# Start-up of the key/value projection: context loading, duplication of the last 64 context columns, and order of the first four key tiles

A Trainium2 kernel in raw Bass, reviewed for correctness before it was run.

## The reference

~~~python
import numpy as np
import jax
import jax.numpy as jnp
def _softmax(x, axis=-1):
    return jax.nn.softmax(x, axis=axis)
def _gelu(x):
    return jax.nn.gelu(x, approximate=True)
def _silu(x):
    return jax.nn.silu(x)
def _sigmoid(x):
    return jax.nn.sigmoid(x)
def _layernorm(x, axis=-1, eps=1e-05):
    m = jnp.mean(x, axis=axis, keepdims=True)
    v = jnp.var(x, axis=axis, keepdims=True)
    return (x - m) / jnp.sqrt(v + eps)
def _scatter_add(tgt, idx, src, axis=0):
    return tgt.at[idx].add(src)
def _segment_sum(src, seg, n):
    return jax.ops.segment_sum(src, seg, n)
kernel_name = 'mk_xattn_ffn_d2_seqx_r4_1ad2f1'
def setup_inputs(seed: int=0):
    np.random.seed(seed)
    _w = jnp.asarray
    def _rec_inputs():
        import jax
        import jax.numpy as jnp
        _rk = jax.random.key(seed)
        x = 7.22e-05 + 1 * jax.random.normal(jax.random.fold_in(_rk, 1), (32, 256, 256), jnp.float32)
        _lenS = 256 - jax.random.randint(jax.random.fold_in(_rk, 7), (32,), 0, max(1, 256 // 4) + 1, jnp.int32)
        _lenS2 = 77 - jax.random.randint(jax.random.fold_in(_rk, 8), (32,), 0, max(1, 77 // 4) + 1, jnp.int32)
        _ctx_768P = jax.random.normal(jax.random.fold_in(_rk, 11), (32, 16, 192), jnp.float32)
        _ctx_768c = jax.random.dirichlet(jax.random.fold_in(_rk, 511), 0.3 * jnp.ones((16,), jnp.float32), (32, 77))
        _ctx_768t = jnp.einsum('bsk,bkd->bsd', _ctx_768c, _ctx_768P)
        _ctx_768t = _ctx_768t * jax.lax.rsqrt(jnp.mean(jnp.square(_ctx_768t)) + 1e-12) * 0.953939
        ctx_768 = 2.09791e-05 + 1.00001 * (_ctx_768t + 0.3 * jax.random.normal(jax.random.fold_in(_rk, 611), (32, 77, 192), jnp.float32))
        return (x, ctx_768)
    x, ctx_768 = _rec_inputs()
    def _L0_xattn_setup():
        import jax, jax.numpy as jnp
        import numpy as np
        HEADS = 16
        DIM_HEAD = 64
        key = jax.random.key(seed)
        ks = jax.random.split(key, 7)
        B, Nq, Dq = (4, 512, 256)
        Nk, Dc = (256, 192)
        inner = HEADS * DIM_HEAD
        sq = 1.0 / np.sqrt(Dq)
        sc = 1.0 / np.sqrt(Dc)
        si = 1.0 / np.sqrt(inner)
        return {'x': jax.random.normal(ks[0], (B, Nq, Dq), dtype=jnp.float32), 'context': jax.random.normal(ks[1], (B, Nk, Dc), dtype=jnp.float32), 'Wq': jax.random.normal(ks[2], (Dq, inner), dtype=jnp.float32) * sq, 'Wk': jax.random.normal(ks[3], (Dc, inner), dtype=jnp.float32) * sc, 'Wv': jax.random.normal(ks[4], (Dc, inner), dtype=jnp.float32) * sc, 'Wo': jax.random.normal(ks[5], (inner, Dq), dtype=jnp.float32) * si, 'bo': jax.random.normal(ks[6], (Dq,), dtype=jnp.float32) * 0.01}
    _L0_xattn_all = _L0_xattn_setup()
    _L0_xattn_in = {k: v for k, v in _L0_xattn_all.items() if k in ('Wq', 'Wk', 'Wv', 'Wo', 'bo')}
    del _L0_xattn_all
    def _L0_ffn_setup():
        import jax, jax.numpy as jnp
        import numpy as np
        DIM = 256
        HIDDEN = 768
        SCALE = 1.0 / 127.0
        def _dequant(w_int, dtype):
            return w_int.astype(dtype) * jnp.asarray(SCALE, dtype)
        key = jax.random.key(seed)
        k_x, k_g, k_u, k_d = jax.random.split(key, 4)
        x = jax.random.normal(k_x, (4, 512, DIM), dtype=jnp.float32)
        w_gate = jax.random.randint(k_g, (HIDDEN, DIM), -127, 128, dtype=jnp.int32)
        w_up = jax.random.randint(k_u, (HIDDEN, DIM), -127, 128, dtype=jnp.int32)
        w_down = jax.random.randint(k_d, (DIM, HIDDEN), -127, 128, dtype=jnp.int32)
        return {'x': x, 'w_gate': w_gate, 'w_up': w_up, 'w_down': w_down}
    _L0_ffn_all = _L0_ffn_setup()
    _L0_ffn_in = {k: v for k, v in _L0_ffn_all.items() if k in ('w_gate', 'w_up', 'w_down')}
    del _L0_ffn_all
    def _L1_xattn_setup():
        import jax, jax.numpy as jnp
        import numpy as np
        HEADS = 16
        DIM_HEAD = 64
        key = jax.random.key(seed)
        ks = jax.random.split(key, 7)
        b, n, m = (2, 512, 256)
        query_dim, context_dim = (256, 192)
        inner = HEADS * DIM_HEAD
        s_q = 1.0 / np.sqrt(query_dim)
        s_c = 1.0 / np.sqrt(context_dim)
        s_i = 1.0 / np.sqrt(inner)
        return {'x': jax.random.normal(ks[0], (b, n, query_dim), jnp.float32), 'context': jax.random.normal(ks[1], (b, m, context_dim), jnp.float32), 'Wq': jax.random.normal(ks[2], (query_dim, inner), jnp.float32) * s_q, 'Wk': jax.random.normal(ks[3], (context_dim, inner), jnp.float32) * s_c, 'Wv': jax.random.normal(ks[4], (context_dim, inner), jnp.float32) * s_c, 'Wo': jax.random.normal(ks[5], (inner, query_dim), jnp.float32) * s_i, 'bo': jax.random.normal(ks[6], (query_dim,), jnp.float32) * 0.01}
    _L1_xattn_all = _L1_xattn_setup()
    _L1_xattn_in = {k: v for k, v in _L1_xattn_all.items() if k in ('Wq', 'Wk', 'Wv', 'Wo', 'bo')}
    del _L1_xattn_all
    def _L1_ffn_setup():
        import jax, jax.numpy as jnp
        import numpy as np
        INT8_MAX = 127.0
        def _absmax_scale(x, axes):
            amax = jnp.max(jnp.abs(x), axis=axes, keepdims=True)
            return jnp.maximum(amax, 1e-12) / INT8_MAX
        key = jax.random.key(seed)
        k1, k2 = jax.random.split(key)
        lhs = jax.random.normal(k1, (4, 2048, 256), dtype=jnp.float32)
        rhs = jax.random.normal(k2, (256, 256), dtype=jnp.float32)
        return {'lhs': lhs, 'rhs': rhs}
    _L1_ffn_all = _L1_ffn_setup()
    _L1_ffn_in = {k: v for k, v in _L1_ffn_all.items() if k in ('rhs',)}
    del _L1_ffn_all
    return {'x': x, 'ctx_768': ctx_768, 'L0_xattn_Wq': _L0_xattn_in['Wq'], 'L0_xattn_Wk': _L0_xattn_in['Wk'], 'L0_xattn_Wv': _L0_xattn_in['Wv'], 'L0_xattn_Wo': _L0_xattn_in['Wo'], 'L0_xattn_bo': _L0_xattn_in['bo'], 'L0_ffn_w_gate': _L0_ffn_in['w_gate'], 'L0_ffn_w_up': _L0_ffn_in['w_up'], 'L0_ffn_w_down': _L0_ffn_in['w_down'], 'L1_xattn_Wq': _L1_xattn_in['Wq'], 'L1_xattn_Wk': _L1_xattn_in['Wk'], 'L1_xattn_Wv': _L1_xattn_in['Wv'], 'L1_xattn_Wo': _L1_xattn_in['Wo'], 'L1_xattn_bo': _L1_xattn_in['bo'], 'L1_ffn_rhs': _L1_ffn_in['rhs']}
def reference(x, ctx_768, L0_xattn_Wq, L0_xattn_Wk, L0_xattn_Wv, L0_xattn_Wo, L0_xattn_bo, L0_ffn_w_gate, L0_ffn_w_up, L0_ffn_w_down, L1_xattn_Wq, L1_xattn_Wk, L1_xattn_Wv, L1_xattn_Wo, L1_xattn_bo, L1_ffn_rhs):
    import jax
    import jax.numpy as jnp
    def _L0_xattn_ref(x, context, Wq, Wk, Wv, Wo, bo):
        import jax, jax.numpy as jnp
        import numpy as np
        HEADS = 16
        DIM_HEAD = 64
        B, Nq, _ = x.shape
        Nk = context.shape[1]
        h, dh = (HEADS, DIM_HEAD)
        q = (x @ Wq).reshape(B, Nq, h, dh)
        k = (context @ Wk).reshape(B, Nk, h, dh)
        v = (context @ Wv).reshape(B, Nk, h, dh)
        scale = 1.0 / jnp.sqrt(jnp.asarray(dh, dtype=x.dtype))
        scores = jnp.einsum('bqhd,bkhd->bhqk', q, k) * scale
        attn = jax.nn.softmax(scores, axis=-1)
        out = jnp.einsum('bhqk,bkhd->bqhd', attn, v).reshape(B, Nq, h * dh)
        return out @ Wo + bo
    def _L0_ffn_ref(x, w_gate, w_up, w_down):
        import jax, jax.numpy as jnp
        import numpy as np
        DIM = 256
        HIDDEN = 768
        SCALE = 1.0 / 127.0
        def _dequant(w_int, dtype):
            return w_int.astype(dtype) * jnp.asarray(SCALE, dtype)
        wg = _dequant(w_gate, x.dtype)
        wu = _dequant(w_up, x.dtype)
        wd = _dequant(w_down, x.dtype)
        gate = jnp.einsum('bsd,hd->bsh', x, wg)
        up = jnp.einsum('bsd,hd->bsh', x, wu)
        h = jax.nn.silu(gate) * up
        return jnp.einsum('bsh,dh->bsd', h, wd)
    def _L1_xattn_ref(x, context, Wq, Wk, Wv, Wo, bo):
        import jax, jax.numpy as jnp
        import numpy as np
        HEADS = 16
        DIM_HEAD = 64
        b, n, _ = x.shape
        h, d = (HEADS, DIM_HEAD)
        scale = d ** (-0.5)
        q = (x @ Wq).reshape(b, n, h, d).transpose(0, 2, 1, 3)
        k = (context @ Wk).reshape(b, -1, h, d).transpose(0, 2, 1, 3)
        v = (context @ Wv).reshape(b, -1, h, d).transpose(0, 2, 1, 3)
        sim = jnp.einsum('bhid,bhjd->bhij', q, k) * scale
        attn = jax.nn.softmax(sim, axis=-1)
        out = jnp.einsum('bhij,bhjd->bhid', attn, v)
        out = out.transpose(0, 2, 1, 3).reshape(b, n, h * d)
        return out @ Wo + bo
    def _L1_ffn_ref(lhs, rhs):
        import jax, jax.numpy as jnp
        import numpy as np
        INT8_MAX = 127.0
        def _absmax_scale(x, axes):
            amax = jnp.max(jnp.abs(x), axis=axes, keepdims=True)
            return jnp.maximum(amax, 1e-12) / INT8_MAX
        lhs_scale = _absmax_scale(lhs, (2,))
        rhs_scale = _absmax_scale(rhs, (0,))
        q_lhs = jnp.clip(jnp.round(lhs / lhs_scale), -INT8_MAX, INT8_MAX).astype(jnp.int8)
        q_rhs = jnp.clip(jnp.round(rhs / rhs_scale), -INT8_MAX, INT8_MAX).astype(jnp.int8)
        acc = jax.lax.dot_general(q_lhs, q_rhs, (((2,), (0,)), ((), ())), preferred_element_type=jnp.int32)
        return acc.astype(jnp.float32) * lhs_scale * rhs_scale
    x = x + _L0_xattn_ref(_layernorm(x, axis=-1), ctx_768, L0_xattn_Wq, L0_xattn_Wk, L0_xattn_Wv, L0_xattn_Wo, L0_xattn_bo)
    x = x + _L0_ffn_ref(_layernorm(x, axis=-1), L0_ffn_w_gate, L0_ffn_w_up, L0_ffn_w_down)
    x = x + _L1_xattn_ref(_layernorm(x, axis=-1), ctx_768, L1_xattn_Wq, L1_xattn_Wk, L1_xattn_Wv, L1_xattn_Wo, L1_xattn_bo)
    x = x + _L1_ffn_ref(_layernorm(x, axis=-1), L1_ffn_rhs)
    return x
_drawn_inputs = setup_inputs
def setup_inputs(seed=0):
    import zlib
    import numpy as np
    out = dict(_drawn_inputs(seed))
    spreads = {}
    factors = {'L0_xattn_bo': 4.286,
     'L1_xattn_Wq': 8.0,
     'L1_xattn_Wk': 8.0,
     'L1_xattn_Wv': 8.0,
     'L1_xattn_Wo': 8.0,
     'L1_xattn_bo': 8.0,
     'L1_ffn_rhs': 3.421}
    for name, (base, spread) in spreads.items():
        noise = np.random.default_rng([zlib.crc32(name.encode()), seed]).standard_normal(out[name].shape)
        drawn = base * np.exp(spread * noise) if base else spread * noise
        out[name] = jnp.asarray(drawn.astype(out[name].dtype))
    for name, factor in factors.items():
        out[name] = (out[name] * factor).astype(out[name].dtype)
    return out
~~~

## The kernel before

This version passed the check below.

Parts that the change does not touch are left out, as marked.

~~~python
from contextlib import ExitStack
import numpy as np
import concourse.bass as bass
from concourse import mybir
ALU = mybir.AluOpType
ACT = mybir.ActivationFunctionType
F32 = mybir.dt.float32
F32R = mybir.dt.float32r
F16 = mybir.dt.float16
I32 = mybir.dt.int32
AX_X = mybir.AxisListType.X
P = 128
HEADS, DH = 16, 64
UNITS = 4
HPU = HEADS // UNITS
PPU = HPU // 2
EPS = 1e-5
INT8_MAX = 127.0
MAGIC = 1.5 * 2.0 ** 23
def xattn_ffn_kernel(nc, x, ctx, wq0, wk0, wv0, wo0, bo0, w_gate, w_up, w_down,
                     wq1, wk1, wv1, wo1, bo1, rhs, out):
    B, NQ, D = x.shape
    NK, DC = ctx.shape[1], ctx.shape[2]
    INNER = HEADS * DH
    HID = w_gate.shape[0]
    QT = NQ // P
    KT = D // P
    MT = INNER // P
    HC = HID // P
    HALF = MT // 2
    DCR = DC - P
    TOK = B * NK
    HB = 4
    HG = HB * NK
    GRP = 2 * HG
    NG = TOK // GRP
    SUB = [(0, P), (P, P), (2 * P, HG - 2 * P)]
    VR = (GRP + P - 1) // P
    SUBV = [(t * P, min(P, GRP - t * P)) for t in range(VR)]
    assert NG * GRP == TOK and DCR == 64 and KT == 2 and QT == 2 and HC == 6
    NB = 2 * B
    G_SCALE = 0.5 / INT8_MAX
    W_UP = 64.0
    Q_DOWN, O_DOWN = DH ** -0.5 / W_UP, 1.0 / W_UP
    H_UP = 0.5
    HID_SCALE = 0.5 * H_UP / INT8_MAX ** 2
    FFN_SCALE = 1.0 / (H_UP * INT8_MAX)
    stack = ExitStack()
    with stack:
        def sb(name, shape, dt, where=stack):
            return where.enter_context(nc.sbuf_tensor(name, shape, dt))
        def sem(name):
            return stack.enter_context(nc.semaphore(name))
        keys_d = [nc.dram_tensor(f"keys_{l}", (P, B, 2, 2, HALF, NK), F16).ap() for l in range(2)]
        vals_d = [nc.dram_tensor(f"vals_{l}", (2, TOK, INNER), F16).ap() for l in range(2)]
        mid_d = nc.dram_tensor("mid_x", (B, NQ, D), F32).ap()
        nrm_d = nc.dram_tensor("mid_n", (B, NQ, D), F32).ap()
# ... lines 58 to 77 left out
        psum = stack.enter_context(nc.psum_tensor("psum", [P, 8, 512], F32))
# ... lines 79 to 85 left out
        SC = psum[:, 0:2, 0:HPU * NK]
        OV = psum[:, 4, :].rearrange("p (a q) -> p a q", q=NQ)
        OA = psum[:, 5, :].rearrange("p (t d) -> p t d", d=D)
        RG = [psum[:, i, :].rearrange("p (a q) -> p a q", q=NQ) for i in (6, 7, 2, 3)]
        FIRST = psum[:, 0, :].rearrange("p (a q) -> p a q", q=NQ)
# ... lines 91 to 99 left out
        r_sp = x_pair[:, 1, 0:P]
        kf_h = [[sb(f"w{k}{i}_h{l}", [P, INNER], F16, early) for l in range(2)] for k in "kv" for i in range(2)]
        kf_l = [[sb(f"w{k}{i}_l{l}", [P, INNER], F16, early) for l in range(2)] for k in "kv" for i in range(2)]
        cx_all = sb("cx", [P, 2 * 3 * 2 * P], F32, early)
        cx = [cx_all[:, i * 6 * P:(i + 1) * 6 * P].rearrange("p (t c) -> p t c", t=3) for i in range(2)]
        cg = cx_all[:, 0:VR * DC].rearrange("p (t c) -> p t c", t=VR)
        cx16 = sb("cx16", [P, 3, VR, P], F16, early)
        ct = [sb(f"ct{i}", [P, 3, VR * P], F16, early) for i in range(2)]
        c0h, c0l, c1 = ([ct[i][:, k, :] for i in range(2)] for k in range(3))
        c1t = sb("c1t", [P, HG], F16, early)
        qo_land = sb("qo_land", [P, 2, INNER], F32, early)
        int_land = sb("int_land", [P, 6, HID], I32, early)
# ... lines 112 to 115 left out
        s_k = [sem(f"s_k{j}") for j in range(8)]
        s_kh = sem("s_kh")
        s_kl = sem("s_kl")
        s_kp = sem("s_kp")
        s_ri = [sem(f"s_ri{i}") for i in range(6)]
# ... lines 121 to 130 left out
        kv_items = []
        for l, (wk, wv) in enumerate(((wk0, wv0), (wk1, wv1))):
            for k, w in ((0, wk), (2, wv)):
                kv_items.append(([(w[0:P, :], 0, P)], kf_h[k][l][:, :], kf_l[k][l][:, :], P))
                kv_items.append(([(w[P:DC, :], 0, DCR), (w[P:DC, :], DCR, DCR)],
                                 kf_h[k + 1][l][:, :], kf_l[k + 1][l][:, :], P))
        kv_raw = 2 * [raw[:, 0, :], raw[:, 1, :], raw_f2[:, 0:INNER], x_pair[:, :, :].rearrange("p i c -> p (i c)")]
        qo_items = []
        for l, (wq, wo) in enumerate(((wq0, wo0), (wq1, wo1))):
            for k in range(2):
                qo_items.append((wq[k * P:(k + 1) * P, :], wq_h[l][:, k, :], wq_l[l][:, k, :], W_UP))
                src = wo[k * 4 * P:(k + 1) * 4 * P, :].rearrange("(t p) d -> p t d", p=P)
                qo_items.append((src, wo_h[l][:, 4 * k:4 * k + 4, :].rearrange("p t d -> p (t d)"),
                                 wo_l[l][:, 4 * k:4 * k + 4, :].rearrange("p t d -> p (t d)"), W_UP))
        turned = []
        for w, wT in ((w_gate, wgT), (w_up, wuT)):
            for a in range(2):
                src = w[a * 3 * P:(a + 1) * 3 * P, :].rearrange("(t p) d -> p t d", p=P)
                turned.append((src, [wT[:, k, a * 3 * P:(a + 1) * 3 * P].rearrange("p (t q) -> p t q", q=P)
                                     for k in range(KT)]))
        for a in range(KT):
            turned.append((w_down[a * P:(a + 1) * P, :], [wdT[:, :, a * P:(a + 1) * P]]))
        NQO, NT = len(qo_items), len(turned)
        qo_raw = 2 * [qo_land[:, 0, :], qo_land[:, 1, :], raw[:, 0, :], raw[:, 1, :]]
        s_cx = [sem(f"s_cx{i}") for i in range(2)]
        s_ct = sem("s_ct")
        s_cg, s_cgh, s_cgl, s_ctd = sem("s_cg"), sem("s_cgh"), sem("s_cgl"), sem("s_ctd")
        s_wd = [sem(f"s_wd{j}") for j in range(6)]
        s_ch = sem("s_ch")
        s_cl = sem("s_cl")
        s_kv = sem("s_kv")
        s_kvh = sem("s_kvh")
        s_kvf = sem("s_kvf")
        s_sk = [sem(f"s_sk{i}") for i in range(2)]
        s_sv = [sem(f"s_sv{t}") for t in range(VR)]
        HALVES = INNER // 512
        KVL = 2 * MT + VR * HALVES
        KVT = 2 * KVL
        RING = 4
        assert KVT % RING == 0
        def kv_tiles():
            for l in range(2):
                for half in range(2):
                    for m in range(MT):
                        yield l, "k", m, half
                for t in range(VR):
                    for hf in range(HALVES):
                        yield l, "v", t, hf
        def kv_bank(j, kind, a):
            if kind == "k":
                return psum[:, 2 + j % RING, 0:HG]
            return psum[0:SUBV[a][1], 2 + j % RING, 0:512]
        def kv_source(j, kind, a):
            o = kv_bank(j, kind, a)
            return o.rearrange("p (b k) -> p b k", k=NK) if kind == "k" else o
        def kv_place(part, kind, a, b):
# ... lines 187 to 209 left out
        def load_keys(sp, g, b, l):
            for a in range(2):
                rows = slice(a * DH, (a + 1) * DH)
                sp.dma_start(kb[g][rows, a].rearrange("p r m k -> p (r m k)"),
                             keys_d[l][rows, b, g].rearrange("p r m k -> p (r m k)")).then_inc(s_kb[g], 16)
        def turn_rows(sp, b, like):
            sp.wait_ge(s_x16l, b)
# ... lines 217 to 234 left out
        def queries(pe, u, l, b, o, halved):
            for a in range(PPU):
                w = slice((u * PPU + a) * P, (u * PPU + a + 1) * P)
                oo = o[:, a, :].rearrange("p (t q) -> p t q", q=P)
                terms = [(ww, part, k) for k in range(KT) for ww, part in
                         ((wq_h[l], 0), (wq_h[l], 1), (wq_l[l], 0))]
                for q, (ww, part, k) in enumerate(terms):
                    last = product(pe, oo, ww[:, k, w], xT[home(b)][:, :, part, k, :], halved, start=(q == 0),
                                   stop=(q == len(terms) - 1))
# ... lines 244 to 265 left out
            for t in range(QT):
                dve.bn_aggr(mv[:, t, :], st[:, t, :]).then_inc(s_done, 1)
            dve.wait_ge(s_done, QT * (b + 1))
            dve.tensor_scalar(ve[:, :], mv[:, :, 1], EPS, None, ALU.add).then_inc(s_var[k], 1)
        def shift(dve, k, mv, rs, count):
            dve.wait_ge(s_inv[k], count)
            dve.scalar_tensor_tensor(out=nmr[k][:, :], in0=mv[:, :, 0], scalar=-1.0, in1=rs[:, :],
                                     op0=ALU.mult, op1=ALU.mult).then_inc(s_nmr[k], 1)
        def low_rows(dve, b):
            dve.wait_ge(s_x16h, b)
            low(dve, x16[:, :, 1, :], xn, x16[:, :, 0, :]).then_inc(s_x16l, 1)
        def inverse(pool, k, ve, rs, count):
            pool.wait_ge(s_var[k], count)
            pool.tensor_tensor(rs[:, :], ve[:, :], half_neg[:, :], ALU.pow).then_inc(s_inv[k], 1)
        CONVERT_AT = {(1, 16): 0, (1, 20): 1, (1, 42): 2, (1, 46): 3, (2, 16): 4, (2, 20): 5}
        QO_AT = {(0, 43): 0, (0, 47): 1, (1, 6): 2, (1, 24): 3, (1, 50): 4, (2, 6): 5, (2, 24): 6, (3, 43): 7}
        QO_LOW_AT = {(i, j + 1): k for (i, j), k in QO_AT.items()}
        WEIGHT_AT = {3: 2, 7: 3, 17: 4, 20: 5}
        WEIGHTS_AFTER = {(1, 0, 2): 0, (1, 0, 3): 1, (1, 1, 4): 2, (2, 0, 0): 3, (2, 0, 3): 5}
        SPLIT_AT = {29: 0, 33: 1}
        with nc.Block() as block:
            @block.sync
            def _(sp):
                def load_half(n):
                    for (t0, rows), t in zip(SUB, range(3)):
                        src = ctx_t[n * HG + t0:n * HG + t0 + rows, :]
                        sp.dma_start(cx[n % 2][0:rows, t, 0:DC], src).then_inc(s_cx[n % 2], 16)
                        sp.dma_start(cx[n % 2][0:rows, t, DC:2 * P], src[:, P:DC]).then_inc(s_cx[n % 2], 16)
                def load_group(g):
                    t1 = (VR - 1) * P
                    src = ctx_t[g * GRP:(g + 1) * GRP, :]
                    sp.dma_start(cg[:, 0:VR - 1, :], src[0:t1, :].rearrange("(t p) c -> p t c", p=P)).then_inc(s_cg, 16)
                    sp.dma_start(cg[0:GRP - t1, VR - 1, :], src[t1:GRP, :]).then_inc(s_cg, 16)
                def turn_group(g):
                    sp.wait_ge(s_cgl, 2 * g)
                    after(sp, s_kv, (g - 1) * KVT)
                    sp.dma_start_transpose(ct[g % 2][:, :, :].rearrange("p r (t q) -> p (r t) q", q=P),
                                           cx16[:, :, :, :].rearrange("p r t c -> p (r t c)")).then_inc(s_ctd, 16)
                def turn_weights(j):
                    sp.wait_ge(s_int, j + 1)
                    dsts = turned[j][1]
                    n = HID // len(dsts)
                    for k, dst in enumerate(dsts):
                        sp.dma_start_transpose(dst, w16[j % 4][:, k * n:(k + 1) * n]).then_inc(s_wd[j], 16)
                def load_item(j):
                    for src, p0, n in kv_items[j][0]:
                        sp.dma_start(kv_raw[j][p0:p0 + n, :], src).then_inc(s_k[j], 16)
                load_item(0)
                load_item(1)
                load_half(0)
                load_half(1)
                for j in range(2, 4):
                    load_item(j)
                for j in range(4, 8):
                    sp.wait_ge(s_kl, j - 3)
                    load_item(j)
                    if j == 5:
                        sp.wait_ge(s_ct, 4)
                        load_group(1)
                for l, bo in enumerate((bo0, bo1)):
                    src = bo.rearrange("(o d) -> o d", o=1).to_broadcast([P, D])
                    sp.dma_start(bo_b[l][:, :], src).then_inc(s_bo, 16)
                def store_keys(i, l, half):
                    sp.wait_ge(s_kvf, RING + i * KVT + l * KVL + (half + 1) * MT)
                    b0 = (2 * i + half) * HB
                    sp.dma_start(keys_d[l][:, b0:b0 + HB].rearrange("p b g r m k -> p (b g r m k)"),
                                 ks[half][:, :, :, :, :, :].rearrange("p b g r m k -> p (b g r m k)")).then_inc(
                                     s_sk[half], 16)
                def store_values(i, l, t):
                    t0, rows = SUBV[t]
                    sp.wait_ge(s_kvf, RING + i * KVT + l * KVL + 2 * MT + (t + 1) * HALVES)
                    for part in range(2):
                        sp.dma_start(vals_d[l][part, i * GRP + t0:i * GRP + t0 + rows, :],
                                     vs[0:rows, part, t, :]).then_inc(s_sv[t], 16)
                for i in range(NG - 1):
                    if 1 <= i:
# ... lines 342 to 369 left out
                sp.wait_ge(s_sk[0], 16)
                load_keys(sp, 0, 0, 0)
                load_keys(sp, 1, 0, 0)
                sp.wait_ge(s_xn, QT * 2)
                load_rows(2)
                turn_rows(sp, 1, 1)
                store_keys(i, 1, 1)
                for t in range(VR - 1):
                    store_values(i, 1, t)
            @block.gpsimd
            def _(pool):
                for t, value in ((ident, 0.0), (ident16, 0.0), (half_neg, -0.5), (eps, EPS)):
                    pool.memset(t[:, :], value).then_inc(s_z, 1)
                pool.wait_ge(s_z, 4)
                for t in (ident, ident16):
                    pool.affine_select(out=t[:, :], in_=t[:, :], compare_op=ALU.not_equal, fill=1.0, base=0,
                                       pattern=[[-1, P]], channel_multiplier=1).then_inc(s_z, 1)
                for done, j in ((0, 6), (3, 7)):
                    _, hi, lo, rows = kv_items[j]
                    pool.wait_ge(s_k[j], 16 * len(kv_items[j][0]))
                    pool.tensor_scalar(kv_raw[j], kv_raw[j], W_UP, None, ALU.mult).then_inc(s_kp, 1)
                    pool.wait_ge(s_kp, done + 1)
                    pool.tensor_copy(hi, kv_raw[j]).then_inc(s_kp, 1)
                    pool.wait_ge(s_kp, done + 2)
                    pool.tensor_tensor(lo, kv_raw[j][0:rows, :], hi[0:rows, :], ALU.subtract).then_inc(s_kp, 1)
                for t in kb:
                    pool.memset(t[:, :, :, :, :], 0.0).then_inc(s_kz, 1)
                for t in p16:
                    pool.memset(t[:, :, :, :, :], 0.0).then_inc(s_kz, 1)
                def load_ints(j):
                    d, src = int_land[:, j, :], turned[j][0]
                    if len(src.shape) == 3:
                        d = d.rearrange("p (t d) -> p t d", d=D)
                    pool.dma_start(d, src).then_inc(s_ri[j], 16)
                def load_qo(k):
                    if k >= 4:
                        pool.wait_ge(s_wl, k - 3)
                    elif k >= 2:
                        pool.wait_ge(s_kl, k + 3)
                    d, src = qo_raw[k], qo_items[k][0]
                    if len(src.shape) == 3:
                        d = d.rearrange("p (t d) -> p t d", d=D)
                    pool.dma_start(d, src).then_inc(s_ro[k], 16)
                def paced(j):
                    pool.wait_ge(s_kvf, RING + j)
                load_qo(0)
                load_qo(1)
# ... lines 417 to 432 left out
            def _(act):
                def kv_high(j):
                    act.wait_ge(s_k[j], 16 * len(kv_items[j][0]))
                    act.activation(kv_items[j][1], kv_raw[j], ACT.Copy, scale=W_UP).then_inc(s_kh, 1)
                def split_half(n):
                    at, par = slice(n % 2 * HG, (n % 2 + 1) * HG), n // 2 % 2
                    act.wait_ge(s_ct, 2 * n + 1)
                    act.activation(c0h[par][:, at], psum[:, 0, 0:HG], ACT.Copy).then_inc(s_ch, 1)
                    act.wait_ge(s_ct, 2 * n + 2)
                    after(act, s_cl, 2 * n)
                    act.activation(c1t[DCR:P, :], psum[DCR:P, 1, 0:HG], ACT.Copy).then_inc(s_ch, 1)
                    act.activation(c1[par][0:DCR, at], psum[0:DCR, 1, 0:HG], ACT.Copy).then_inc(s_ch, 1)
                def split_group(g, part):
                    if part == 0:
                        act.wait_ge(s_cg, 32 * g)
                        after(act, s_ctd, 16 * (g - 1))
                        act.activation(cx16[:, 0, :, :], cg[:, :, 0:P], ACT.Copy).then_inc(s_cgh, 1)
                    else:
                        act.activation(cx16[:, 2, :, 0:DCR], cg[:, :, P:DC], ACT.Copy).then_inc(s_cgh, 1)
                def high_tile(i, j, l, kind, a, b):
                    if kind == "k" and a == 0:
                        after(act, s_sk[b], 16 * (2 * i + l))
                    if kind == "v" and b == 0:
                        after(act, s_sv[a], 32 * (2 * i + l))
                    act.wait_ge(s_kv, i * KVT + j + 1)
                    act.activation(kv_place(0, kind, a, b), kv_source(j, kind, a), ACT.Copy,
                                   scale=O_DOWN).then_inc(s_kvh, 1)
                kv_high(0)
                kv_high(1)
                split_half(0)
                def qo_high(k):
                    _, hi, lo, scale = qo_items[k]
                    act.wait_ge(s_ro[k], 16)
                    act.activation(hi, qo_raw[k], ACT.Copy, scale=scale).then_inc(s_wh, 1)
                for i in range(NG):
                    for j, tile in enumerate(kv_tiles()):
                        high_tile(i, j, *tile)
                        if i == 0 and j == 1:
                            split_half(1)
                        if i == 0 and j in WEIGHT_AT:
                            kv_high(WEIGHT_AT[j])
                        if i < NG - 1 and j in SPLIT_AT:
                            split_group(i + 1, SPLIT_AT[j])
                        if (i, j) in QO_AT:
                            qo_high(QO_AT[i, j])
                        if (i, j) == (NG - 1, 21):
                            act.wait_ge(s_xt, 1)
                            high(act, turned_rows(0, 0),
                                 FIRST.rearrange("p k (t q) -> p t k q", q=P)).then_inc(s_xh, 1)
                        if (i, j) == (NG - 1, 28):
                            act.wait_ge(s_q, 1)
                            high(act, qT_h[0][:, :, :], RG[0], Q_DOWN).then_inc(s_qh, 1)
                        if (i, j) == (NG - 1, 35):
                            act.wait_ge(s_nmr[0], 1)
                            normalise(act, xn, x_in, rs1, 0, s_xn)
                            cast_rows(act, 1)
            @block.vector
            def _(dve):
                def kv_low(j):
                    _, hi, lo, rows = kv_items[j]
                    dve.wait_ge(s_kh, j + 1)
                    dve.scalar_tensor_tensor(out=lo, in0=kv_raw[j][0:rows, :], scalar=W_UP, in1=hi[0:rows, :],
                                             op0=ALU.mult, op1=ALU.subtract).then_inc(s_kl, 1)
                def split_half(n):
                    at, par = slice(n % 2 * HG, (n % 2 + 1) * HG), n // 2 % 2
                    dve.wait_ge(s_ch, 3 * n + 1)
                    dve.tensor_tensor(c0l[par][:, at], psum[:, 0, 0:HG], c0h[par][:, at],
                                      ALU.subtract).then_inc(s_cl, 1)
                    dve.wait_ge(s_ch, 3 * n + 3)
                    dve.tensor_tensor(c1[par][DCR:P, at], psum[DCR:P, 1, 0:HG], c1t[DCR:P, :],
                                      ALU.subtract).then_inc(s_cl, 1)
                def split_group(g, part):
                    dve.wait_ge(s_cgh, 2 * (g - 1) + part + 1)
                    if part == 0:
                        low(dve, cx16[:, 1, :, :], cg[:, :, 0:P], cx16[:, 0, :, :]).then_inc(s_cgl, 1)
                    else:
                        low(dve, cx16[:, 2, :, DCR:P], cg[:, :, P:DC], cx16[:, 2, :, 0:DCR]).then_inc(s_cgl, 1)
                def low_tile(i, j, l, kind, a, b):
                    dve.wait_ge(s_kvh, i * KVT + j + 1)
                    dve.scalar_tensor_tensor(out=kv_place(1, kind, a, b), in0=kv_source(j, kind, a), scalar=O_DOWN,
                                             in1=kv_place(0, kind, a, b), op0=ALU.mult,
                                             op1=ALU.subtract).then_inc(s_kvf, 1)
                kv_low(0)
                kv_low(1)
                split_half(0)
                def convert(j):
                    dve.wait_ge(s_ri[j], 16)
                    if j < 4:
                        dve.wait_ge(s_kp, 3)
                    else:
                        dve.wait_ge(s_wd[j - 4], 16 * len(turned[j - 4][1]))
                    o, i = w16[j % 4], int_land[:, j, :]
                    if len(turned[j][1]) == KT:
                        o = o.rearrange("p (k t q) -> p k t q", k=KT, q=P)
                        i = i.rearrange("p (t k q) -> p k t q", k=KT, q=P)
                        for k in range(KT):
                            last = dve.tensor_copy(o[:, k], i[:, k])
                    else:
                        last = dve.tensor_copy(o, i)
                    last.then_inc(s_int, 1)
                def qo_low(k):
                    _, hi, lo, scale = qo_items[k]
# ... lines 535 to 551 left out
                def round_rhs():
                    dve.wait_ge(s_rq, 5)
                    dve.tensor_scalar(r_q2, r_q, -INT8_MAX, MAGIC, ALU.max, ALU.add).then_inc(s_rq, 1)
                    dve.wait_ge(s_rq, 6)
                    dve.tensor_scalar(r_q, r_q2, MAGIC, None, ALU.subtract).then_inc(s_rq, 1)
                def spread_scale(t):
                    if t == 0:
                        dve.wait_ge(s_rq, 7)
                    else:
                        dve.wait_ge(s_rt, 3)
                    dve.tensor_scalar(r_sp, ident[:, :], 0.0, r_scale[:, t:t + 1], ALU.mult, ALU.add).then_inc(s_rq, 1)
                def place_rhs():
                    dve.wait_ge(s_rt, 2)
                    dve.tensor_copy(rhs_q[:, :, :], psum[:, 1, :].rearrange("p (t d) -> p t d", d=D)).then_inc(s_rq, 1)
                for i in range(NG):
                    for j, tile in enumerate(kv_tiles()):
                        low_tile(i, j, *tile)
                        if i == 0 and j == 1:
                            split_half(1)
                        if i == 0 and j in WEIGHT_AT:
                            kv_low(WEIGHT_AT[j])
                        if i < NG - 1 and j in SPLIT_AT:
                            split_group(i + 1, SPLIT_AT[j])
                        if (i, j) in CONVERT_AT:
                            convert(CONVERT_AT[i, j])
                        if (i, j) in QO_LOW_AT:
                            qo_low(QO_LOW_AT[i, j])
                        if (i, j) == (2, 44):
                            scales_of_rhs()
                        if (i, j) == (2, 46):
                            round_rhs()
                        if (i, j) == (2, 47):
                            spread_scale(0)
                        if (i, j) == (2, 50):
                            spread_scale(1)
# ... lines 587 to 602 left out
                            dve.wait_ge(s_xh, 1)
                            low(dve, turned_rows(0, 1), FIRST.rearrange("p k (t q) -> p t k q", q=P),
                                turned_rows(0, 0)).then_inc(s_xl, 1)
                        if (i, j) == (3, 28):
                            dve.wait_ge(s_qh, 1)
                            low_q(dve, 0, RG[0]).then_inc(s_ql, 1)
                        if (i, j) == (3, 30):
                            dve.wait_ge(s_x, 32)
                            spreads(dve, x_in, st1, s_st)
                            moments(dve, 0, st1, mv1, ve1, s_st, s_mv, 1)
                        if (i, j) == (3, 33):
                            shift(dve, 0, mv1, rs1, 1)
                        if (i, j) == (3, 37):
                            low_rows(dve, 1)
            @block.tensor
            def _(pe):
                def turn_half(n):
                    pe.wait_ge(s_cx[n % 2], 96 * (n // 2 + 1))
                    after(pe, s_cl, 2 * n)
                    for k in range(2):
                        for (t0, rows), t in zip(SUB, range(3)):
                            last = pe.transpose(psum[:, k, t0:t0 + rows], cx[n % 2][0:rows, t, k * P:(k + 1) * P],
                                                ident[0:rows, 0:rows])
                        last.then_inc(s_ct, 1)
                def tile_product(i, j, l, kind, a, b):
                    par = i % 2
                    if l == 0:
                        pe.wait_ge(s_kl, 2 if kind == "k" else 4)
                    else:
                        pe.wait_ge(*((s_kl, 6) if kind == "k" else (s_kp, 6)))
                    if l == 0 and kind == "k" and a == 0:
                        if i == 0:
                            pe.wait_ge(s_cl, 2 * b + 2)
                        elif b == 0:
                            pe.wait_ge(s_ctd, 16 * i)
                    pe.wait_ge(s_kvf, i * KVT + j + 1)
                    o = kv_bank(j, kind, a)
                    h0, l0, h1 = c0h[par], c0l[par], c1[par]
                    if kind == "k":
                        w, ts = slice(a * P, (a + 1) * P), slice(b * HG, (b + 1) * HG)
                        terms = [(kf_h[0][l][:, w], h0[:, ts]), (kf_h[0][l][:, w], l0[:, ts]),
                                 (kf_l[0][l][:, w], h0[:, ts]), (kf_h[1][l][:, w], h1[:, ts]),
                                 (kf_l[1][l][:, w], h1[:, ts])]
                    else:
                        w = slice(b * 512, (b + 1) * 512)
                        ts = slice(SUBV[a][0], SUBV[a][0] + SUBV[a][1])
                        terms = [(h0[:, ts], kf_h[2][l][:, w]), (l0[:, ts], kf_h[2][l][:, w]),
                                 (h0[:, ts], kf_l[2][l][:, w]), (h1[:, ts], kf_h[3][l][:, w]),
                                 (h1[:, ts], kf_l[3][l][:, w])]
                    for q, (lhsT, r) in enumerate(terms):
                        last = pe.matmul(o, lhsT, r, start=(q == 0), stop=(q == len(terms) - 1))
                    last.then_inc(s_kv, 1)
                def turn_rhs():
                    pe.wait_ge(s_rr, 16)
                    pe.wait_ge(s_cl, 4)
                    for t in range(KT):
                        for k in range(KT):
                            last = pe.transpose(psum[:, 0, t * D + k * P:t * D + (k + 1) * P],
                                                rhs_raw[:, k * D + t * P:k * D + (t + 1) * P], ident[:, :])
                    last.then_inc(s_rt, 1)
                def turn_back():
                    pe.wait_ge(s_rq, 7)
                    for k in range(KT):
                        for t in range(KT):
                            last = pe.transpose(psum[:, 1, k * D + t * P:k * D + (t + 1) * P],
                                                r_q[:, t, k * P:(k + 1) * P], ident[:, :])
                    last.then_inc(s_rt, 1)
                def turn_scales(t, steps):
                    pe.wait_ge(s_rq, steps)
                    pe.transpose(psum[:, 0, t * P:(t + 1) * P], r_sp, ident[:, :]).then_inc(s_rt, 1)
                pe.sem_inc(s_kvf, RING)
                pe.wait_ge(s_z, 6)
                turn_half(0)
                for i in range(NG):
                    for j, tile in enumerate(kv_tiles()):
                        tile_product(i, j, *tile)
                        if i == 0 and j == 3:
                            turn_half(1)
                        if (i, j) == (2, 42):
                            turn_rhs()
                        if (i, j) == (2, 49):
                            turn_back()
                            turn_scales(0, 8)
                        if (i, j) == (3, 0):
                            turn_scales(1, 9)
                        if (i, j) == (3, 20):
                            pe.wait_ge(s_rq, 11)
                            pe.wait_ge(s_xn, QT)
                            turn(pe, FIRST, xn).then_inc(s_xt, 1)
                        if (i, j) == (3, 24):
                            pe.wait_ge(s_xl, 1)
                            queries(pe, 0, 0, 0, RG[0], False)
                        if (i, j) == (3, 27):
# ... lines 696 to 751 left out
        FAR = range(-3, 4)
        def layers(h):
            return {d: (h + d) // B if 0 <= h + d < NB else None for d in FAR}
        LOW_DVE = (1, 4)
        LOW_POOL = tuple(c for c in range(HC) if c not in LOW_DVE)
# ... lines 757 to 810 left out
        LOOPS = ((4, B - 4), (B + 4, NB - 4))
# ... lines 812 to 825 left out
        with nc.Block() as block:
            @block.sync
            def _(sp):
# ... lines 829 to 845 left out
                sp.sem_inc(s_ys, 16)
                t0, rows = SUBV[VR - 1]
                for part in range(2):
                    sp.dma_start(vals_d[1][part, (NG - 1) * GRP + t0:(NG - 1) * GRP + t0 + rows, :],
                                 vs[0:rows, part, VR - 1, :]).then_inc(s_sv[VR - 1], 16)
                for half in range(2):
                    sp.wait_ge(s_sk[half], 16 * 2 * NG)
# ... lines 853 to 921 left out
            def _(pe):
                def scores(k, u, t, k_need, halved):
# ... lines 924 to 928 left out
                    for a in range(PPU):
                        o = SC[:, t, a * 2 * NK:(a + 1) * 2 * NK].rearrange("p (a k) -> p a k", k=NK)
                        ts = slice(t * P, (t + 1) * P)
                        for q, (w, part) in enumerate(((qT_h[i], 0), (qT_h[i], 1), (qT_l[i], 0))):
                            last = product(pe, o, w[:, a, ts], kb[u // 2][:, :, part, u % 2 * PPU + a, :], halved,
                                           start=(q == 0), stop=(q == 2))
                    last.then_inc(s_s, 1)
                def project(k, u, l):
                    pe.wait_ge(s_ol, k + 1)
                    for t in range(QT):
                        for a in range(PPU):
                            ts, m = slice(t * P, (t + 1) * P), u * PPU + a
                            for q, (oo, ww) in enumerate(((oT_h[u % 2], wo_h[l]), (oT_l[u % 2], wo_h[l]),
                                                          (oT_h[u % 2], wo_l[l]))):
                                first = u == 0 and t == 0 and a == 0 and q == 0
                                last = product(pe, OA[:, t, :], oo[:, a, ts], ww[:, m, :], l == 0 or u != 1,
                                               start=first, stop=(u == UNITS - 1 and a == PPU - 1 and q == 2),
                                               skip_group_check=True)
                    if u == UNITS - 1:
                        last.then_inc(s_oa, 1)
                def weigh_values(k, u, v_need, p_need):
# ... lines 950 to 952 left out
                    for a in range(PPU):
                        for q, (part, pp) in enumerate(((0, 0), (0, 1), (1, 0))):
                            for b in range(2):
                                hd = 2 * a + b
# ... lines 957 to 960 left out
                def gate_up(c, o):
                    for a, w in ((0, wgT), (1, wuT)):
                        oo = o[:, a, :].rearrange("p (t q) -> p t q", q=P)
                        terms = [(k, part) for k in range(KT) for part in range(2)]
                        for q, (k, part) in enumerate(terms):
                            last = product(pe, oo, w[:, k, c * P:(c + 1) * P], x2T[:, :, part, k, :], True,
                                           start=(q == 0), stop=(q == len(terms) - 1))
                    last.then_inc(s_g, 1)
                def down(t, o):
                    terms = [(c, hh) for c in range(HC) for hh in (hT_h, hT_l)]
                    for q, (c, hh) in enumerate(terms):
                        last = product(pe, o[:, 0, :], hh[:, c, t * P:(t + 1) * P], wdT[:, c, :], True, start=(q == 0),
                                       stop=(q == len(terms) - 1))
# ... lines 974 to 1038 left out
            def _(act):
                def body(h, like, lay, plan):
# ... lines 1041 to 1061 left out
                    for u in range(UNITS):
# ... lines 1063 to 1097 left out
                        if u == 0 and lay[-2] is not None:
                            act.wait_ge(s_nmr[1], h - 1)
                            if lay[-2] == 0 or like == B + 2:
                                after(act, s_x216l, h - 2)
                            normalise(act, x2, x1, rs2, 1, s_x2)
# ... lines 1103 to 1128 left out
            def _(dve):
                def body(h, like, lay, plan):
# ... lines 1131 to 1168 left out
                    for u in range(UNITS):
# ... lines 1170 to 1273 left out
                        if u == 3 and lay[-1] is not None:
                            dve.wait_ge(s_oa, h)
                            dve.wait_ge(s_xb, h)
                            after(dve, s_x2, QT * (h - 1))
                            if lay[-1] == 0 or like == B + 1:
                                after(dve, s_yx, h - 1)
                            dve.scalar_tensor_tensor(out=x1[:, :, :], in0=OA, scalar=O_DOWN, in1=x_res[:, :, :],
# ... lines 1281 to 1338 left out
_INS = ['x', 'ctx_768', 'L0_xattn_Wq', 'L0_xattn_Wk', 'L0_xattn_Wv', 'L0_xattn_Wo', 'L0_xattn_bo',
        'L0_ffn_w_gate', 'L0_ffn_w_up', 'L0_ffn_w_down', 'L1_xattn_Wq', 'L1_xattn_Wk', 'L1_xattn_Wv',
        'L1_xattn_Wo', 'L1_xattn_bo', 'L1_ffn_rhs']
_OUTS = [((32, 256, 256), 'float32')]
def kernel(**inputs):
# ... lines 1344 to 1349 left out
    for name in _INS:
        a = _np.ascontiguousarray(inputs[name])
        arrays[f"in_{name}_dram"] = a
        args.append(nc.dram_tensor(f"in_{name}_dram", a.shape, _mybir.dt.from_np(a.dtype), kind="ExternalInput").ap())
    for i, (shape, dtype) in enumerate(_OUTS):
        dt = _mybir.dt.from_np(_np.dtype(dtype))
        args.append(nc.dram_tensor(f"out_{i}_dram", shape, dt, kind="ExternalOutput").ap())
# ... lines 1357 to 1360 left out
~~~

## The change

The change shortens the time until the first key tiles run. The context rows are loaded once, the first half of them first in the queue, and GpSimd copies the last 64 context columns beside themselves instead of a second set of strided DMAs. The first four key tiles are issued term by term across the four ring banks, so TensorE can start on the first high parts while the remaining operands are still being split. The second context split and two weight splits move a few tiles later to match.

~~~diff
--- before.py
+++ after.py
@@ -153,8 +153,9 @@
         NQO, NT = len(qo_items), len(turned)
         qo_raw = 2 * [qo_land[:, 0, :], qo_land[:, 1, :], raw[:, 0, :], raw[:, 1, :]]
         s_cx = [sem(f"s_cx{i}") for i in range(2)]
         s_ct = sem("s_ct")
+        s_cxd = sem("s_cxd")
         s_cg, s_cgh, s_cgl, s_ctd = sem("s_cg"), sem("s_cgh"), sem("s_cgl"), sem("s_ctd")
         s_wd = [sem(f"s_wd{j}") for j in range(6)]
         s_ch = sem("s_ch")
         s_cl = sem("s_cl")
@@ -279,19 +280,18 @@
             pool.tensor_tensor(rs[:, :], ve[:, :], half_neg[:, :], ALU.pow).then_inc(s_inv[k], 1)
         CONVERT_AT = {(1, 16): 0, (1, 20): 1, (1, 42): 2, (1, 46): 3, (2, 16): 4, (2, 20): 5}
         QO_AT = {(0, 43): 0, (0, 47): 1, (1, 6): 2, (1, 24): 3, (1, 50): 4, (2, 6): 5, (2, 24): 6, (3, 43): 7}
         QO_LOW_AT = {(i, j + 1): k for (i, j), k in QO_AT.items()}
-        WEIGHT_AT = {3: 2, 7: 3, 17: 4, 20: 5}
+        WEIGHT_AT = {5: 2, 9: 3, 17: 4, 20: 5}
         WEIGHTS_AFTER = {(1, 0, 2): 0, (1, 0, 3): 1, (1, 1, 4): 2, (2, 0, 0): 3, (2, 0, 3): 5}
         SPLIT_AT = {29: 0, 33: 1}
         with nc.Block() as block:
             @block.sync
             def _(sp):
                 def load_half(n):
                     for (t0, rows), t in zip(SUB, range(3)):
                         src = ctx_t[n * HG + t0:n * HG + t0 + rows, :]
-                        sp.dma_start(cx[n % 2][0:rows, t, 0:DC], src).then_inc(s_cx[n % 2], 16)
-                        sp.dma_start(cx[n % 2][0:rows, t, DC:2 * P], src[:, P:DC]).then_inc(s_cx[n % 2], 16)
+                        sp.dma_start(cx[n][0:rows, t, 0:DC], src).then_inc(s_cx[n], 16)
                 def load_group(g):
                     t1 = (VR - 1) * P
                     src = ctx_t[g * GRP:(g + 1) * GRP, :]
                     sp.dma_start(cg[:, 0:VR - 1, :], src[0:t1, :].rearrange("(t p) c -> p t c", p=P)).then_inc(s_cg, 16)
@@ -309,11 +309,11 @@
                         sp.dma_start_transpose(dst, w16[j % 4][:, k * n:(k + 1) * n]).then_inc(s_wd[j], 16)
                 def load_item(j):
                     for src, p0, n in kv_items[j][0]:
                         sp.dma_start(kv_raw[j][p0:p0 + n, :], src).then_inc(s_k[j], 16)
+                load_half(0)
                 load_item(0)
                 load_item(1)
-                load_half(0)
                 load_half(1)
                 for j in range(2, 4):
                     load_item(j)
                 for j in range(4, 8):
@@ -383,8 +383,11 @@
                 pool.wait_ge(s_z, 4)
                 for t in (ident, ident16):
                     pool.affine_select(out=t[:, :], in_=t[:, :], compare_op=ALU.not_equal, fill=1.0, base=0,
                                        pattern=[[-1, P]], channel_multiplier=1).then_inc(s_z, 1)
+                for n in range(2):
+                    pool.wait_ge(s_cx[n], 48)
+                    pool.tensor_copy(cx[n][:, :, DC:2 * P], cx[n][:, :, P:DC]).then_inc(s_cxd, 1)
                 for done, j in ((0, 6), (3, 7)):
                     _, hi, lo, rows = kv_items[j]
                     pool.wait_ge(s_k[j], 16 * len(kv_items[j][0]))
                     pool.tensor_scalar(kv_raw[j], kv_raw[j], W_UP, None, ALU.mult).then_inc(s_kp, 1)
@@ -456,19 +459,19 @@
                         after(act, s_sv[a], 32 * (2 * i + l))
                     act.wait_ge(s_kv, i * KVT + j + 1)
                     act.activation(kv_place(0, kind, a, b), kv_source(j, kind, a), ACT.Copy,
                                    scale=O_DOWN).then_inc(s_kvh, 1)
+                split_half(0)
                 kv_high(0)
                 kv_high(1)
-                split_half(0)
                 def qo_high(k):
                     _, hi, lo, scale = qo_items[k]
                     act.wait_ge(s_ro[k], 16)
                     act.activation(hi, qo_raw[k], ACT.Copy, scale=scale).then_inc(s_wh, 1)
                 for i in range(NG):
                     for j, tile in enumerate(kv_tiles()):
                         high_tile(i, j, *tile)
-                        if i == 0 and j == 1:
+                        if i == 0 and j == 3:
                             split_half(1)
                         if i == 0 and j in WEIGHT_AT:
                             kv_high(WEIGHT_AT[j])
                         if i < NG - 1 and j in SPLIT_AT:
@@ -511,11 +514,11 @@
                     dve.wait_ge(s_kvh, i * KVT + j + 1)
                     dve.scalar_tensor_tensor(out=kv_place(1, kind, a, b), in0=kv_source(j, kind, a), scalar=O_DOWN,
                                              in1=kv_place(0, kind, a, b), op0=ALU.mult,
                                              op1=ALU.subtract).then_inc(s_kvf, 1)
+                split_half(0)
                 kv_low(0)
                 kv_low(1)
-                split_half(0)
                 def convert(j):
                     dve.wait_ge(s_ri[j], 16)
                     if j < 4:
                         dve.wait_ge(s_kp, 3)
@@ -565,9 +568,9 @@
                     dve.tensor_copy(rhs_q[:, :, :], psum[:, 1, :].rearrange("p (t d) -> p t d", d=D)).then_inc(s_rq, 1)
                 for i in range(NG):
                     for j, tile in enumerate(kv_tiles()):
                         low_tile(i, j, *tile)
-                        if i == 0 and j == 1:
+                        if i == 0 and j == 3:
                             split_half(1)
                         if i == 0 and j in WEIGHT_AT:
                             kv_low(WEIGHT_AT[j])
                         if i < NG - 1 and j in SPLIT_AT:
@@ -616,15 +619,32 @@
                             low_rows(dve, 1)
             @block.tensor
             def _(pe):
                 def turn_half(n):
-                    pe.wait_ge(s_cx[n % 2], 96 * (n // 2 + 1))
+                    pe.wait_ge(s_cx[n], 48)
+                    pe.wait_ge(s_cxd, n + 1)
                     after(pe, s_cl, 2 * n)
                     for k in range(2):
                         for (t0, rows), t in zip(SUB, range(3)):
                             last = pe.transpose(psum[:, k, t0:t0 + rows], cx[n % 2][0:rows, t, k * P:(k + 1) * P],
                                                 ident[0:rows, 0:rows])
                         last.then_inc(s_ct, 1)
+                def first_tiles():
+                    h0, l0, h1 = c0h[0][:, 0:HG], c0l[0][:, 0:HG], c1[0][:, 0:HG]
+                    for q, (w, r, s_need, need) in enumerate((
+                            (kf_h[0][0], h0, s_kh, 1), (kf_h[0][0], l0, s_cl, 1), (kf_l[0][0], h0, s_kl, 1),
+                            (kf_h[1][0], h1, s_kh, 2), (kf_l[1][0], h1, s_kl, 2))):
+                        pe.wait_ge(s_need, need)
+                        if q == 0:
+                            pe.wait_ge(s_ch, 1)
+                        if q == 3:
+                            pe.wait_ge(s_ch, 3)
+                            pe.wait_ge(s_cl, 2)
+                        for j in range(RING):
+                            last = pe.matmul(kv_bank(j, "k", j), w[:, j * P:(j + 1) * P], r, start=(q == 0),
+                                             stop=(q == 4))
+                            if q == 4:
+                                last.then_inc(s_kv, 1)
                 def tile_product(i, j, l, kind, a, b):
                     par = i % 2
                     if l == 0:
                         pe.wait_ge(s_kl, 2 if kind == "k" else 4)
@@ -674,9 +694,12 @@
                 pe.wait_ge(s_z, 6)
                 turn_half(0)
                 for i in range(NG):
                     for j, tile in enumerate(kv_tiles()):
-                        tile_product(i, j, *tile)
+                        if i == 0 and j == 0:
+                            first_tiles()
+                        if i > 0 or j >= RING:
+                            tile_product(i, j, *tile)
                         if i == 0 and j == 3:
                             turn_half(1)
                         if (i, j) == (2, 42):
                             turn_rhs()
~~~

## The check

The check is the build for the chip, then a run in the instruction-level simulator with its race detector on. The run must end, and the outputs must be finite and agree with the reference within bounds. The ways it can end:

A. it passes
B. a data race: two accesses to the same memory (SBUF, PSUM or DRAM) that nothing orders, a PSUM bank conflict among them
C. a semaphore race: a wait that different increments can meet, or an increment or clear that is not ordered with a wait and can change what the wait sees
D. deadlock or hang: instructions wait on each other for ever, whether the build finds the cycle, the simulator stops, or the run times out
E. NaN or inf turns up in an output or on the way
F. wrong values: finite, but they differ from the reference by more than the check allows
G. a read of memory that was never written or still holds another tile's data, or an access out of bounds
H. the build refuses the kernel: no space, an operand or instruction that the hardware rules do not allow, or a check of the builder such as low-precision accumulation
I. the chip stops the program with an error

## The review, before the run

**Sizes.** `HG` = 4·77 = 308, so `SUB` = (0,128), (128,128), (256,52). `GRP` = 616, so `VR` = 5. Each `cx[n]` is [128, 3, 256] fp32.

**Column copy on GpSimd (least trusted).** `load_half` writes `cx[n][0:rows, t, 0:DC]`, so for t = 2 only partitions 0..51 are filled. The new copy is `pool.tensor_copy(cx[n][:, :, DC:2 * P], cx[n][:, :, P:DC])`, over all 128 partitions and all three t.
- It reads `cx[n][52:128, 2, 128:192]`, which is 76 partitions × 64 words per half.
- No visible code writes those bytes first. Pool's earlier memsets cover only `ident`, `ident16`, `half_neg` and `eps`. `cx_all` is its own `early` tensor, and `load_group(1)` comes later, after `s_ct` reaches 4.
- The simulator holds NaN there, so the copy, if such a read is let through, reads NaN and writes it to columns 192..255 of the same rows.
- The old second DMA used `0:rows` on both sides and never touched these rows.

**Does that NaN spread?** It should not reach the output.
- `turn_half` transposes only `cx[n % 2][0:rows, t, ...]`.
- `cg` covers columns 0..959. Group loads overwrite all of `cx[0]` (columns 0..767).
- The unloaded tail `cg[104:128, 4, :]` lies on `cx[1]` t = 0 columns 0..191, which are loaded on all 128 partitions.
- The bad rows of `cx[1]` begin at column 1280, outside `cg`.

So the arithmetic survives. What fails is the read itself, if never-written or non-finite operands are checked per instruction.

**Order of the copy.** Three DMAs add 48 to `s_cx[n]`, and Pool waits for 48. PE waits for `s_cx[n]` 48 and `s_cxd` n + 1. `load_group(1)` waits `s_ct` 4, which follows both copies through PE. No race.

**`first_tiles` operands.**
- q = 0 needs `kf_h[0][0]` (`s_kh` 1) and `c0h` (`s_ch` 1).
- q = 1 needs `c0l` (`s_cl` 1).
- q = 2 needs `kf_l[0][0]` (`s_kl` 1).
- q = 3 needs `kf_h[1][0]` (`s_kh` 2) and both halves of `c1` (`s_ch` 3, `s_cl` 2).
- q = 4 needs `s_kl` 2.

All are waited for. Terms, weight columns `j * P` and token range 0:HG match `tile_product` for half 0.

**PSUM.** The four open groups use banks 2, 3, 4 and 5, one each, so no `start` clears another group's bits. ACT and DVE use banks 0 and 1 meanwhile. `turn_half(1)` waits `s_cl` 2, which follows ACT's reads because DVE first waited `s_ch` 3.

**Counts.** `first_tiles` gives `s_kv` four increments. Tile 4 waits `s_kvf` 5, which is RING plus the first `low_tile`. Dropping the waits for 1..4 loses nothing, because PE's own `sem_inc(s_kvf, RING)` comes earlier in its stream.

**Deadlock.**
- ACT runs split(0), weights 0 and 1, tiles 0..3, split(1). DVE runs the same order.
- PE runs `first_tiles`, then `turn_half(1)`, then tile 4. `turn_half(1)` needs only the loads, the copy and `s_cl` 2.
- Tile 8 needs `s_cl` 4, delivered after DVE's tile 3.
- `s_kl` 3 and 4 now arrive at j = 5 and 9, before the value tiles at j = 16. Weights 4 and 5 are unchanged.
- SP's waits for `s_kl` 1..4 and `s_ct` 4 form no cycle. Pool's new waits depend only on DMAs issued without conditions.

**Reuse.** `c1t` is rewritten after `s_cl` 2. `kv_raw[4..7]` are reloaded after the matching `kv_low`. Safe.

**Build.** The copy is SBUF to SBUF, fp32, with equal [128, 3, 64] shapes and no PSUM operand. Legal.

**Numerics.** Terms and their order per tile are unchanged.

The only suspicion not closed by a line is the full-height copy over a 52-row tail.

A 0.24, B 0.03, C 0.03, D 0.02, E 0.21, F 0.01, G 0.44, H 0.01, I 0.01

Forecast: G

## The result

The version read memory that it had not written, or went out of bounds.

~~~text
RuntimeError: Attempt to read data for sbuf tensor cx (id: 65) accessed memory that's partially uninitialized
~~~

## The repair

A later version passed the same check. Against the failing version:

~~~diff
--- before.py
+++ after.py
@@ -380,19 +380,20 @@
             def _(pool):
                 for t, value in ((ident, 0.0), (ident16, 0.0), (half_neg, -0.5), (eps, EPS)):
                     pool.memset(t[:, :], value).then_inc(s_z, 1)
                 pool.wait_ge(s_z, 4)
                 for t in (ident, ident16):
                     pool.affine_select(out=t[:, :], in_=t[:, :], compare_op=ALU.not_equal, fill=1.0, base=0,
                                        pattern=[[-1, P]], channel_multiplier=1).then_inc(s_z, 1)
                 for n in range(2):
                     pool.wait_ge(s_cx[n], 48)
-                    pool.tensor_copy(cx[n][:, :, DC:2 * P], cx[n][:, :, P:DC]).then_inc(s_cxd, 1)
+                    for rows, ts in ((P, slice(0, 2)), (SUB[2][1], slice(2, 3))):
+                        pool.tensor_copy(cx[n][0:rows, ts, DC:2 * P], cx[n][0:rows, ts, P:DC]).then_inc(s_cxd, 1)
                 for done, j in ((0, 6), (3, 7)):
                     _, hi, lo, rows = kv_items[j]
                     pool.wait_ge(s_k[j], 16 * len(kv_items[j][0]))
                     pool.tensor_scalar(kv_raw[j], kv_raw[j], W_UP, None, ALU.mult).then_inc(s_kp, 1)
                     pool.wait_ge(s_kp, done + 1)
                     pool.tensor_copy(hi, kv_raw[j]).then_inc(s_kp, 1)
                     pool.wait_ge(s_kp, done + 2)
                     pool.tensor_tensor(lo, kv_raw[j][0:rows, :], hi[0:rows, :], ALU.subtract).then_inc(s_kp, 1)
                 for t in kb:
@@ -615,19 +616,19 @@
                             moments(dve, 0, st1, mv1, ve1, s_st, s_mv, 1)
                         if (i, j) == (3, 33):
                             shift(dve, 0, mv1, rs1, 1)
                         if (i, j) == (3, 37):
                             low_rows(dve, 1)
             @block.tensor
             def _(pe):
                 def turn_half(n):
                     pe.wait_ge(s_cx[n], 48)
-                    pe.wait_ge(s_cxd, n + 1)
+                    pe.wait_ge(s_cxd, 2 * (n + 1))
                     after(pe, s_cl, 2 * n)
                     for k in range(2):
                         for (t0, rows), t in zip(SUB, range(3)):
                             last = pe.transpose(psum[:, k, t0:t0 + rows], cx[n % 2][0:rows, t, k * P:(k + 1) * P],
                                                 ident[0:rows, 0:rows])
                         last.then_inc(s_ct, 1)
                 def first_tiles():
                     h0, l0, h1 = c0h[0][:, 0:HG], c0l[0][:, 0:HG], c1[0][:, 0:HG]
                     for q, (w, r, s_need, need) in enumerate((
~~~

## Which parts matter

Each of these was run through the same check:

- only the part of the repair at lines 389 to 389 (from `pool.tensor_copy(cx[n][:, :, DC:2 * P], cx[n][:, :, P:DC]).then_inc(s_`) of the failing version: failed with a data race ("RaceCondition: Single-core race (core 0) / READ(cx) without proper synchronization with prior op WRITE(cx) which is Pool instruction #13, but this READ is only synchronized with Pool instructions through #12. / Prior Instruction I-287 :  PL TensorCopy out=[dt.float32@cx_set+704:[[1536, 52], [1, 64]]] in=[dt.float32@cx_set+640:[[1536, 52], [1, 64]]]  update:S[s_cxd]++1")
- only the part of the repair at lines 624 to 624 (from `pe.wait_ge(s_cxd, n + 1)`) of the failing version: read memory that it had not written, or went out of bounds, as before

## Why

The fault is one line on GpSimd:

`pool.tensor_copy(cx[n][:, :, DC:2 * P], cx[n][:, :, P:DC]).then_inc(s_cxd, 1)`

It copies all 128 partitions of all three row blocks. The loads do not fill all of them. `HG` is 4·77 = 308, so `SUB` is (0, 128), (128, 128), (256, 52). `load_half` writes `cx[n][0:rows, t, 0:DC]`, which for t = 2 covers partitions 0 to 51 only.

The copy therefore reads `cx[n][52:128, 2, 128:192]`, which is 76 partitions of 64 words. No line shown writes those bytes before it. `load_group(1)`, which later lands on those bytes of `cx[0]` through `cg`, is issued only after `s_ct` reaches 4, and that needs both halves transposed.

Pool waits for `s_cx[n]` to reach 48. That is the correct count for three loads, but for block 2 it says only that its 52 rows have landed. The copy then reads a range partly written and partly not, and the tool reports `cx` as "partially uninitialized". The message does not name the instruction or the half. By Pool's order the copy for n = 0 comes first and would be the one that stops.

The earlier version had no such read. Its second DMA wrote `cx[n % 2][0:rows, t, DC:2 * P]` from DRAM and kept `0:rows` on the destination. When the DMA became an on-chip copy, the row limit was lost.

The repair splits each copy in two: `P` rows for blocks 0 and 1, and `SUB[2][1]` = 52 rows for block 2. Every byte read has then been loaded. This cures the fault and does not merely silence the check. `turn_half` transposes only `cx[n % 2][0:rows, t, k * P:(k + 1) * P]`, so the rows no longer copied were never needed.

The split also doubles the increments: `s_cxd` rises by 2 per half. The second repaired line, `pe.wait_ge(s_cxd, 2 * (n + 1))`, follows from that.

The runs of parts show both lines are needed:

- With the split alone, the old wait `n + 1` is 1 for half 0. The first copy already meets it, so PE may transpose block 2 before its copy is ordered. The race report names that copy: its output is at `cx_set+704`, which is 2·256 + 192, on 52 partitions, and its input is at 640 = 2·256 + 128. The read, which by the code shown is PE's transpose, is synchronized with Pool only through instruction #12, and the copy is #13.
- With the wait alone, the full-height copy remains and the run fails on the unwritten read as before. Only two increments of `s_cxd` would then exist against a wait for 4 at half 1, so PE would hang there if it got that far (not run).

The rest of the original change has nothing to do with the failure. `first_tiles`, the new `WEIGHT_AT`, the moved `split_half` calls and the reordered loads stay as they were in the version that passes.

The evidence does not settle whether the copied values would have reached an output if the read had been allowed. By the lines shown they would not.

## On a chip

Probably no harm: the copy would move leftover bytes into columns 192 to 255 of rows 52 to 127 of block 2, and the lines shown transpose only `0:rows`, while `cg` either overwrites those bytes or ends before them. This rests on the code shown alone; some lines are left out and nothing was run on a chip.

## The review in hindsight

The review named the fault and chose the right letter. The deciding step was setting the row counts of the load beside those of the copy: "for t = 2 only partitions 0..51 are filled", then "It reads `cx[n][52:128, 2, 128:192]`". It also compared the old DMA, which "used `0:rows` on both sides"; strictly, only the destination was written so, and the source was the DRAM slice `src[:, P:DC]` of the same `rows` rows.

It followed the bad rows through the transposes and the `cg` alias and concluded that "What fails is the read itself", on the condition that operands are checked per instruction, and the read is what the tool reported. That separated G from F. The 0.21 on E hedged over whether the checker would object to the read or to a NaN, and the forecast still fell on the right side.

Its clearances of `first_tiles`, the semaphore counts and the order of the engines hold: those lines are unchanged in the version that passes, except the `s_cxd` wait, which was right for one copy per half and was rescaled with the split.

## What to carry to other kernels

When a DMA limited to `0:rows` is replaced by an engine copy, carry the row limit over and compare the copy's source range with what the loads wrote, block by block, the short last block above all. A full load count on a semaphore shows that the loads have landed, not that they cover the range read next. When one instruction is split into two that each increment a semaphore, rescale every wait on it: here the split without the new wait turned an unwritten read into a race.
